# A change to a kernel

A Trainium2 kernel in raw Bass. Each change is traced through the code before it is run; then its result is given, and at the end why.

## The reference

~~~python
import numpy as np
import jax
import jax.numpy as jnp
def _softmax(x, axis=-1):
    return jax.nn.softmax(x, axis=axis)
def _gelu(x):
    return jax.nn.gelu(x, approximate=True)
def _silu(x):
    return jax.nn.silu(x)
def _sigmoid(x):
    return jax.nn.sigmoid(x)
def _layernorm(x, axis=-1, eps=1e-05):
    m = jnp.mean(x, axis=axis, keepdims=True)
    v = jnp.var(x, axis=axis, keepdims=True)
    return (x - m) / jnp.sqrt(v + eps)
def _scatter_add(tgt, idx, src, axis=0):
    return tgt.at[idx].add(src)
def _segment_sum(src, seg, n):
    return jax.ops.segment_sum(src, seg, n)
kernel_name = 'mk_cond_resid_d2_seqx_r4_e851e7'
def setup_inputs(seed: int=0):
    np.random.seed(seed)
    _w = jnp.asarray
    def _rec_inputs():
        import jax
        import jax.numpy as jnp
        _rk = jax.random.key(seed)
        x = -0.0002928 + 1 * jax.random.normal(jax.random.fold_in(_rk, 1), (32, 256, 256), jnp.float32)
        _lenS = 256 - jax.random.randint(jax.random.fold_in(_rk, 7), (32,), 0, max(1, 256 // 4) + 1, jnp.int32)
        _lenS2 = 256 - jax.random.randint(jax.random.fold_in(_rk, 8), (32,), 0, max(1, 256 // 4) + 1, jnp.int32)
        cond_1024 = 0.0061147 + 1.02565 * jax.random.normal(jax.random.fold_in(_rk, 11), (32, 256), jnp.float32)
        return (x, cond_1024)
    x, cond_1024 = _rec_inputs()
    def _L0_cond_setup():
        import jax, jax.numpy as jnp
        import numpy as np
        D, HS, HE, E, K = (256, 512, 256, 8, 2)
        B, T = (4, 256)
        N_SHARED = 1
        key = jax.random.key(seed)
        ks = jax.random.split(key, 9)
        g = lambda k, shape, s: jax.random.normal(k, shape, jnp.float32) * s
        return {'x': g(ks[0], (B, T, D), 1.0), 't_emb': g(ks[1], (B, D), 1.0), 'router_W': g(ks[2], (2 * D, E), 0.01), 'router_bias': jnp.zeros((E,), jnp.float32), 'w1': g(ks[3], (D, HS), 0.02), 'w3': g(ks[4], (D, HS), 0.02), 'w2': g(ks[5], (HS, D), 0.02), 'W1e': g(ks[6], (E, D, HE), 0.02), 'W2e': g(ks[7], (E, HE, D), 0.02)}
    _L0_cond_all = _L0_cond_setup()
    _L0_cond_in = {k: v for k, v in _L0_cond_all.items() if k in ('router_W', 'router_bias', 'w1', 'w3', 'w2', 'W1e', 'W2e')}
    del _L0_cond_all
    def _L1_cond_setup():
        import jax, jax.numpy as jnp
        import numpy as np
        LATENT = 256
        key = jax.random.key(seed)
        k1, k2, k3, k4 = jax.random.split(key, 4)
        B, T, D = (64, 128, LATENT)
        h_t = jax.random.normal(k1, (B, D), dtype=jnp.float32)
        z = jax.random.normal(k2, (B, T, D), dtype=jnp.float32)
        bound = 1.0 / np.sqrt(2 * D)
        W = jax.random.uniform(k3, (D, 2 * D), minval=-bound, maxval=bound, dtype=jnp.float32)
        b = jax.random.uniform(k4, (D,), minval=-bound, maxval=bound, dtype=jnp.float32)
        alpha = jnp.full((D,), 0.1, dtype=jnp.float32)
        return {'h_t': h_t, 'z': z, 'W': W, 'b': b, 'alpha': alpha}
    _L1_cond_all = _L1_cond_setup()
    _L1_cond_in = {k: v for k, v in _L1_cond_all.items() if k in ('W', 'b', 'alpha')}
    del _L1_cond_all
    return {'x': x, 'cond_1024': cond_1024, 'L0_cond_router_W': _L0_cond_in['router_W'], 'L0_cond_router_bias': _L0_cond_in['router_bias'], 'L0_cond_w1': _L0_cond_in['w1'], 'L0_cond_w3': _L0_cond_in['w3'], 'L0_cond_w2': _L0_cond_in['w2'], 'L0_cond_W1e': _L0_cond_in['W1e'], 'L0_cond_W2e': _L0_cond_in['W2e'], 'L1_cond_W': _L1_cond_in['W'], 'L1_cond_b': _L1_cond_in['b'], 'L1_cond_alpha': _L1_cond_in['alpha']}
def reference(x, cond_1024, L0_cond_router_W, L0_cond_router_bias, L0_cond_w1, L0_cond_w3, L0_cond_w2, L0_cond_W1e, L0_cond_W2e, L1_cond_W, L1_cond_b, L1_cond_alpha):
    import jax
    import jax.numpy as jnp
    def _L0_cond_ref(x, t_emb, router_W, router_bias, w1, w3, w2, W1e, W2e):
        import jax, jax.numpy as jnp
        import numpy as np
        D, HS, HE, E, K = (256, 512, 256, 8, 2)
        B, T = (4, 256)
        N_SHARED = 1
        Bb, Tt, C = x.shape
        xf = x.reshape(-1, C)
        tf = jnp.broadcast_to(t_emb[:, None, :], (Bb, Tt, C)).reshape(-1, C)
        N = xf.shape[0]
        shared = jax.nn.silu(xf @ w1) * (xf @ w3) @ w2
        s = jax.nn.sigmoid((jnp.concatenate([xf, tf], axis=-1) @ router_W).astype(jnp.float32))
        sel_scores = s + router_bias
        _, topk_idx = jax.lax.top_k(sel_scores, K)
        s_sel = jnp.take_along_axis(s, topk_idx, axis=1)
        denom = s_sel.sum(axis=1, keepdims=True)
        gates = jnp.where(denom > 1e-09, s_sel / (denom + 1e-09), 1.0 / K).astype(x.dtype)
        combine = jnp.zeros((N, E), x.dtype).at[jnp.arange(N)[:, None], topk_idx].add(gates)
        h = jax.nn.gelu(jnp.einsum('nc,ech->enh', xf, W1e), approximate=False)
        y = jnp.einsum('enh,ehc->enc', h, W2e)
        routed = jnp.einsum('ne,enc->nc', combine, y)
        return ((shared + routed) / (N_SHARED + K)).reshape(Bb, Tt, C)
    def _L1_cond_ref(h_t, z, W, b, alpha):
        import jax, jax.numpy as jnp
        import numpy as np
        LATENT = 256
        D = h_t.shape[-1]
        Wh = W[:, :D]
        Wz = W[:, D:]
        leak = 1.0 - alpha
        def step(h, z_t):
            gate = jax.nn.sigmoid(h @ Wh.T + z_t @ Wz.T + b)
            h_new = jnp.tanh(h * leak + gate * z_t)
            return (h_new, h_new)
        _, hs = jax.lax.scan(step, h_t, jnp.swapaxes(z, 0, 1))
        return jnp.swapaxes(hs, 0, 1)
    x = x + _L0_cond_ref(x, cond_1024, L0_cond_router_W, L0_cond_router_bias, L0_cond_w1, L0_cond_w3, L0_cond_w2, L0_cond_W1e, L0_cond_W2e)
    x = x + _L1_cond_ref(cond_1024, x, L1_cond_W, L1_cond_b, L1_cond_alpha)
    return x
_drawn_inputs = setup_inputs
def setup_inputs(seed=0):
    import zlib
    import numpy as np
    out = dict(_drawn_inputs(seed))
    spreads = {'L0_cond_router_bias': (0.0, 0.548), 'L1_cond_alpha': (0.10000000149011612, 0.6)}
    factors = {'L0_cond_router_W': 7.679,
     'L0_cond_w1': 7.038,
     'L0_cond_w3': 6.938,
     'L0_cond_w2': 6.949,
     'L0_cond_W1e': 4.391,
     'L0_cond_W2e': 4.18,
     'L1_cond_b': 47.419}
    for name, (base, spread) in spreads.items():
        noise = np.random.default_rng([zlib.crc32(name.encode()), seed]).standard_normal(out[name].shape)
        drawn = base * np.exp(spread * noise) if base else spread * noise
        out[name] = jnp.asarray(drawn.astype(out[name].dtype))
    for name, factor in factors.items():
        out[name] = (out[name] * factor).astype(out[name].dtype)
    return out
~~~

## The kernel

This version passes the check below. Parts that the changes do not touch are left out, as marked.

~~~python
from contextlib import ExitStack
from itertools import count
import concourse.bass as bass
from concourse import mybir
F32 = mybir.dt.float32
F16 = mybir.dt.float16
I32 = mybir.dt.int32
ALU = mybir.AluOpType
ACT = mybir.ActivationFunctionType
AX_X = mybir.AxisListType.X
P = 128
TOPK = 2
# ... lines 13 to 54 left out
LOGITS_UNIT = [2, 9, 34, 56, 90, 111]
# ... lines 56 to 451 left out
SPARE = [MISC[_u] for _u in sorted(MISC)]
# ... lines 453 to 457 left out
N_ROUTE_LINKS = 11
MASK_LINK = 5
N_PLACE_LINKS = 11
SLOT_LINK = 10
OWNER_LINK = 9
def moe_gated_recurrence(nc, x, cond, router_w, router_b, w1, w3, w2, w1e, w2e, gate_w, gate_b, alpha, out):
    NB, T, C = x.shape
    E, _, HE = w1e.shape
    HS = w1.shape[1]
    KC = C // P
    TT = P // NB
    NJ = max(SECTIONS)
    TG = GROUP * TT
    G = TG * NB
    HALF = TG // 2
    COLS = KC * NB
    MID = HS // P
    NPAIR = max(PAIRS)
    NT = 2 * NPAIR
    NSTEP = T
    TS = 3 * HALF
    assert KC == 2 and HE == 2 * P and MID == 4 and E == 8 and TILE0[NS] * TT == T and GROUP == MID
    assert all(j % GROUP == 0 and (j * P * TOPK + E * (P - 1)) // P <= 2 * (j + 4) - 1 for j in SECTIONS)
    WUP = 64.0
    UP = 0.5 * WUP
    WDN = 64.0
    KEEP = 128.0
    HALVED = 0.5 / KEEP
    WSH = KEEP / (N_SHARED + TOPK)
    SHARE = 1.0 / ((N_SHARED + TOPK) * WDN)
    x_slots = [nc.dram_tensor(f"x_slots_{n}", [NT * P, 2 * C], F16).ap() for n in ("even", "odd")]
    y_slots = [nc.dram_tensor(f"y_slots_{n}", [NT * P, C], F32).ap() for n in ("even", "odd")]
    x_in = x.rearrange("b (q t j) c -> q b t (j c)", t=TT, j=GROUP)
    out_v = out.rearrange("b (a t j) c -> a b t (j c)", t=TT, j=2)
    with ExitStack() as ctx:
        def sb(name, shape, dt=F32):
            return ctx.enter_context(nc.sbuf_tensor(name, shape, dt))
        def sem(name):
            return ctx.enter_context(nc.semaphore(name))
        bank = [ctx.enter_context(nc.psum_tensor(f"bank{i}", [P, 512], F32)) for i in range(8)]
        up_ps = bank[0:2]
        down_ps = bank[2]
        turn3 = bank[0:3]
        y_ps = bank[3:5]
        gate_ps = bank[5:7]
        spare = bank[7]
        HL = ("high", "low")
        w1e_s = [[[sb(f"w1e_{h}_{k}{m}", [P, E, P], F16) for m in range(HE // P)] for k in range(KC)] for h in HL]
        w2e_s = [[sb(f"w2e_{h}_{k}", [P, E, C], F16) for k in range(HE // P)] for h in HL]
        w13_s = [sb(f"w13_{h}", [P, 2, KC, HS], F16) for h in HL]
        w2_s = [sb(f"w2_{h}", [P, MID, C], F16) for h in HL]
        gwt = [sb(f"gwt_{h}", [P, 2 * KC, C], F16) for h in HL]
        rw = sb("rw", [P, 2 * KC, E])
        rwx = [sb(f"rwx_{h}", [P, KC, E], F16) for h in HL]
        gb = sb("gb", [P, C], F16)
        al = sb("al", [P, KC])
        leak = sb("leak", [P, KC])
        leak_all = sb("leak_all", [P, KC, NB])
        ident = sb("ident", [P, P])
        ident_keep = sb("ident_keep", [P, P])
        below = sb("below", [P, P], F16)
        ones16 = sb("ones16", [P, P], F16)
        cond_t = sb("cond_t", [P, KC, NB, TT])
        cond_lg = sb("cond_lg", [P, E])
        rbias = sb("rbias", [P, E])
        zeros = sb("zeros", [P, 4 * C], F16)
        zero2 = sb("zero2", [P, 2])
# ... lines 525 to 565 left out
        owner_c = sb("owner_c", [P, NT])
        owner = sb("owner", [P, 2, NPAIR], I32)
        slot = sb("slot", [P, NJ, E])
        slot_up = sb("slot_up", [P, NJ, E])
        slot_dn = sb("slot_dn", [P, NJ, E])
        top_slot = sb("top_slot", [P, NJ])
        low_slot = sb("low_slot", [P, NJ])
        is_top, is_low, gate_top, gate_low = part_a, part_b, slot, smask
        where = sb("where", [P, 3, NJ, TOPK], I32)
        gate2 = sb("gate2", [P, 3, NJ, TOPK])
        NIN = 4
        xe = sb("xe", [P, NIN, 2, KC, 2 * P], F16)
        full32 = sb("full32", [P, 2, 512])
        NR = 4
        hid = [sb(f"hid_{h}", [P, NR, 512], F16) for h in HL]
        NYS = 3
        y_pair = sb("y_pair", [P, NYS, 2 * C])
        NYG = 2 * GROUP
        y_got = sb("y_got", [P, NYG, TOPK, C])
        x_res = sb("x_res", [P, GROUP, C])
        r_part = sb("r_part", [P, 2, C])
        r_sum = sb("r_sum", [P, GROUP, C])
        gb_in, gb_full, cond_in = r_sum[0:2, 0], r_sum[0:2, 1], r_sum[0:NB, 2]
        NZQ = 6
        zq = sb("zq", [P, NZQ, TG, KC, NB])
        kept = sb("kept", [P, 2, KC, NB])
        taken = sb("taken", [P, 2, KC, NB])
        NZS = 3
        zs = [sb(f"zs_{h}", [P, NZS, HALF, KC, NB], F16) for h in HL]
        hist = sb("hist", [P, TS, KC, NB])
        hs = [sb(f"hs_{h}", [P, 2, KC, NB], F16) for h in HL]
        th = sb("th", [P, 2, KC, NB])
        pre = sb("pre", [P, 2, KC, NB])
        o_ch = sb("o_ch", [P, KC, 2, NB, TT])
        o_tok = sb("o_tok", [P, 2, 2, C])
        NSTAGE = 4
        gb_hi, gb_lo, gb_lo2 = (zs[0][0:2, i].rearrange("p t k b -> p (t k b)")[:, 0:C] for i in range(3))
        NW = 4 * C
        stage = y_got[:].rearrange("p j i c -> p (j i c)").rearrange("p (n w) -> p n w", n=NSTAGE)
        gw = hist[:].rearrange("p t k b -> p (t k b)")[:, 0:KC * 2 * C].rearrange("p (k c) -> p k c", k=KC)
        s_x = [sem(f"s_x{i}") for i in range(NXT)]
        s_xs = [sem(f"s_xs{i}") for i in range(NXP)]
        s_res = sem("s_res")
        s_rw = sem("s_rw")
        s_rbias = sem("s_rbias")
        s_small = sem("s_small")
        s_cond = sem("s_cond")
        s_gw = sem("s_gw")
        s_stage = [sem(f"s_stage{i}") for i in range(NSTAGE)]
        s_ident = sem("s_ident")
        s_zero0 = sem("s_zero0")
        s_zero = [sem(f"s_cleared{i}") for i in range(4)]
        s_const = sem("s_const")
        s_convhi = sem("s_convhi")
        s_conv = sem("s_conv")
        s_turn0 = sem("s_turn0")
        s_gwhi = sem("s_gwhi")
        s_gwlo = sem("s_gwlo")
        s_condt = sem("s_condt")
        s_clg_ps = sem("s_clg_ps")
        s_xin = [sem(f"s_xin{i}") for i in range(NIN)]
        s_up = sem("s_up")
        s_su = sem("s_su")
        s_prod = sem("s_prod")
        s_hi = sem("s_hi")
        s_lo = sem("s_lo")
        s_down = sem("s_down")
# ... lines 633 to 669 left out
        s_out = [sem(f"s_out{i}") for i in range(4)]
# ... lines 671 to 676 left out
        def released(eng, what, part):
            at = SPARE.index((what, part))
            if at == 0:
                return
            what, part = SPARE[at - 1]
            if what == OUT:
                eng.wait_ge(s_otok, part + 1)
            elif what == LOGITS:
                eng.wait_ge(s_lg, part + 1)
            elif what == SUM:
                eng.wait_ge(s_z, part[0] * KC + part[1] + 1)
            else:
                eng.wait_ge(s_rk, part + 1)
# ... lines 690 to 710 left out
        def after_shared(eng, u, at):
            last = UNITS[u.i - u.run - 1]
            use = max(v for v in range(2 * last.run + 2) if v % 3 == at)
# ... lines 714 to 719 left out
        def shared_free(eng, u, i):
            use, first = 2 * u.run + i, u.i - u.run
            if use < 3 and first == 0:
                return
            if use < 2:
                eng.wait_ge(s_hi, first - 1 + use)
# ... lines 726 to 749 left out
        def conv_parts(key):
# ... lines 751 to 755 left out
            if kind == "w2e":
                k, part = divmod(i, 2)
                some = slice(part * (E // 2), (part + 1) * (E // 2))
                src = w2e[some, k * P:(k + 1) * P, :].rearrange("e p c -> p e c")
                return src, [w[k][:, some].rearrange("p e c -> p (e c)") for w in w2e_s], 1, E // 2, C
# ... lines 761 to 775 left out
        def by_token(bank):
            return bank[:].rearrange("p (j b t) -> p t j b", b=NB, t=TT)
        def flat3(ap):
            return ap.rearrange("p k b -> p (k b)")
        def gate_sums(s):
            at_col = (s % HALF) * COLS
            return gate_ps[(s // HALF) % 2][:, at_col:at_col + COLS]
        def z_of(c):
            return zq[:, c // 2 % NZQ, (c % 2) * HALF:(c % 2 + 1) * HALF]
        block = ctx.enter_context(nc.Block())
        @block.sync
        def _(sp):
            def load_x(q):
                if q >= NXT:
                    tokens_free(sp, q - NXT)
                sp.dma_start(x_tok[:, q % NXT].rearrange("p j c -> p (j c)"), x_in[q]).then_inc(s_x[q % NXT], 16)
            def load_res(q):
                if q > 0:
                    sp.wait_ge(s_r, q * GROUP)
                sp.dma_start(x_res[:].rearrange("p j c -> p (j c)"), x_in[q]).then_inc(s_res, 16)
            def turn_x(q, tiles=(0, 1, 2, 3)):
                if q >= NXS:
                    sp.wait_ge(s_up, FIRST_SHARED[q - NXS] + MID)
                for i in range(2):
                    if 2 * i in tiles:
                        sp.wait_ge(s_xlo, 2 * q + i + 1)
                    for j in (2 * i, 2 * i + 1) if 2 * i in tiles else ():
                        sp.dma_start_transpose(xs[:, q % NXS].rearrange("p h k s -> p (h k) s")[:, :, j * P:(j + 1) * P],
                                               halves(q)[:, j].rearrange("p h c -> p (h c)")).then_inc(s_xs[q % NXP], 16)
            def load_weight(n):
                src, _, a, k, w = conv_parts(CONV[n])
                if n >= NSTAGE:
                    sp.wait_ge(s_conv, n - NSTAGE + 1)
                dst = stage[:, n % NSTAGE, 0:a * k * w]
                if a == 1:
                    sp.dma_start(dst.rearrange("p (k w) -> p k w", k=k), src).then_inc(s_stage[n % NSTAGE], 16)
                else:
                    sp.dma_start(dst.rearrange("p (a k w) -> p a k w", a=a, k=k), src
                                 ).then_inc(s_stage[n % NSTAGE], 16)
            def load_pair(n, p):
                nth = PAIR0[n] + p
                if nth >= NIN:
                    sp.wait_ge(s_up, PAIR_UNIT[nth - NIN] + 1)
                rows = P if p == PAIRS[n] - 1 else 2 * P
                sp.dma_start_transpose(xe[:, nth % NIN].rearrange("p h k s -> p (h k) s")[:, :, 0:rows],
                                       x_slots[n % 2][2 * p * P:2 * p * P + rows, :]).then_inc(s_xin[nth % NIN], 16)
            def first_pairs(n):
                scattered(sp, n)
                for p in range(NIN):
                    load_pair(n, p)
            def store(c):
                sp.wait_ge(s_otok, c + 1)
                sp.dma_start(out_v[c], o_tok[:, c % 2].rearrange("p j c -> p (j c)")).then_inc(s_out[c % 4], 16)
            def store_pair(u):
                if u.k == 0 and u.n >= 2:
                    sp.wait_ge(s_r, TILE0[u.n - 1])
                sp.wait_ge(s_ev, u.nth + 1)
                n_rows = tiles_of(u) * P
                sp.dma_start(y_slots[u.n % 2][2 * u.k * P:2 * u.k * P + n_rows, :].rearrange("(i p) c -> p i c", p=P),
                             y_pair[:, u.nth % NYS, 0:tiles_of(u) * C].rearrange("p (i c) -> p i c", c=C)
                             ).then_inc(s_yw[u.nth % NYS], 16)
            def prepare(at):
                for q in range(NXT, N_GROUPS):
                    for i in range(2):
                        if PREP_UNIT[q] + i == at:
                            if q >= N_TURN:
                                turn_x(q, (2 * i, 2 * i + 1))
                            if i == 1 and q + NXT < N_GROUPS:
                                load_x(q + NXT)
            def body(u):
                for q in range(N_GROUPS):
                    if u.i == FINISH[q] - 2:
                        load_res(q)
                if u.kind == EXPERT and u.k + NIN < PAIRS[u.n]:
                    load_pair(u.n, u.k + NIN)
                elif u.kind == EXPERT and u.n + 1 < NS and follows(u.n + 1):
                    if u.k + NIN == PAIRS[u.n]:
                        scattered(sp, u.n + 1)
                    load_pair(u.n + 1, u.k + NIN - PAIRS[u.n])
                done = units_at(u.i - DOWN_LAG, EXPERT)
                if done and (u.kind == EXPERT or u.run == 0):
                    store_pair(done)
                    if u.kind == SHARED:
                        store_pair(units_at(u.i - 1, EXPERT))
                prepare(u.i)
                for n in range(NSTAGE + N_SHARED_CONV, len(CONV)):
                    if CONV_SLOT[n - NSTAGE] + 1 == u.i:
                        load_weight(n)
                if MISC.get(u.i, (None,))[0] == OUT:
                    store(MISC[u.i][1])
                for n in range(NS):
                    if u.i + NEXT_LEAD == FIRST_PAIR[n] and not follows(n):
                        first_pairs(n)
            for q in range(NXT):
                load_x(q)
            sp.wait_ge(s_x[1], 16)
            for n in range(N_ACT_LOADS, NSTAGE):
                load_weight(n)
            for k in range(KC):
                sp.dma_start(al[:, k:k + 1], alpha.rearrange("(k p a) -> k p a", p=P, a=1)[k]).then_inc(s_small, 16)
            sp.dma_start(gb_in[:], gate_b.rearrange("(a c) -> a c", a=1).broadcast_to([2, C])).then_inc(s_small, 16)
            sp.dma_start(gw, gate_w.rearrange("(k p) c -> p k c", p=P)).then_inc(s_gw, 16)
            for n in range(NSTAGE, NSTAGE + N_SHARED_CONV):
                load_weight(n)
            for u in UNITS:
                body(u)
            for part in range(4):
                sp.wait_ge(s_out[part], 16 * (NSTEP // HALF // 4))
        @block.gpsimd
        def _(pool):
            nc.gpsimd.memset(zeros[:], 0.0).then_inc(s_zero0, 1)
            nc.gpsimd.memset(zero2[:], 0.0).then_inc(s_zero0, 1)
            nc.gpsimd.memset(ident[:], 0.0).then_inc(s_ident, 1)
            nc.gpsimd.memset(below[:], 1.0).then_inc(s_ident, 1)
            nc.gpsimd.memset(ident_keep[:], 0.0).then_inc(s_ident, 1)
            pool.wait_ge(s_ident, 3)
            nc.gpsimd.affine_select(out=ident[:], in_=ident[:], compare_op=ALU.not_equal, fill=1.0,
                                    base=0, pattern=[[-1, P]], channel_multiplier=1).then_inc(s_ident, 1)
            nc.gpsimd.affine_select(out=below[:], in_=below[:], compare_op=ALU.is_gt, fill=0.0,
                                    base=0, pattern=[[1, P]], channel_multiplier=-1).then_inc(s_ident, 1)
            nc.gpsimd.affine_select(out=ident_keep[:], in_=ident_keep[:], compare_op=ALU.not_equal, fill=KEEP,
                                    base=0, pattern=[[-1, P]], channel_multiplier=1).then_inc(s_ident, 1)
            pool.iota(full_at[:], pattern=[[P, NJ]], base=0, channel_multiplier=0,
                      allow_small_or_imprecise_dtypes=True).then_inc(s_ident, 1)
            pool.iota(tile_no[:], pattern=[[1, NT]], base=0, channel_multiplier=0,
                      allow_small_or_imprecise_dtypes=True).then_inc(s_ident, 1)
            cleared = {}
            def clear_slots(at, par, first, last):
                cleared[at] = first < last
                if first < last:
                    pool.dma_start(x_slots[par][2 * first * P:2 * last * P, :].rearrange("(a p i) c -> p a (i c)", p=P, i=2),
                                   zeros[:].rearrange("p (a c) -> p a c", a=1).broadcast_to([P, last - first, 4 * C])
                                   ).then_inc(s_zero[at], 16)
            pool.wait_ge(s_conv, N_ACT_LOADS)
            pool.wait_ge(s_zero0, 2)
            clear_slots(0, 0, 0, PAIRS[0])
            passed = [0]
            def pass_fence():
                passed[0] += 1
                if passed[0] > 1:
                    pool.wait_ge(s_fence, passed[0] - 1)
                nc.gpsimd.tensor_tensor(fence_pool[:], zero2[:, 0:1], zero2[:, 1:2], ALU.mult).then_inc(s_fence, 1)
            def at_slots(n, j, k):
                return bass.IndirectOffsetOnAxis(ap=where[:, n % 3, j, k:k + 1], axis=0)
            def third(first, i):
                if i % 3 == 0:
                    pool.wait_ge(s_down, first + i // 3 - DOWN_LAG)
                elif i % 3 == 2:
                    pool.wait_ge(s_up, first + i // 3 + 1)
            def half(first, i):
                if i % 2 == 0:
                    pool.wait_ge(s_down, first + i // 2 - DOWN_LAG)
                else:
                    pool.wait_ge(s_up, first + i // 2 + 1)
            def after_step(steps, n, j, k):
                if n in steps and steps[n][j * TOPK + k] >= 0:
                    pool.wait_ge(s_step, steps[n][j * TOPK + k] + 1)
            def scatter(n, j):
                if j == 0:
                    pool.wait_ge(s_xlo, TILE0[n + 1] // 2)
                    pool.wait_ge(s_chain, n * N_PLACE_LINKS + SLOT_LINK)
                    if n < 4 and cleared[n]:
                        pool.wait_ge(s_zero[n], 16)
# ... lines 939 to 966 left out
            def body(u):
                paced = False
                for n in range(NS):
                    for at, steps, transfer in ((SCATTER_AT, SCATTER_STEP, scatter), (GATHER_AT, GATHER_STEP, gather)):
                        for j in range(SECTIONS[n]):
                            if at[n][j] == u.i:
# ... lines 973 to 980 left out
                    clear_slots(3, 1, PAIRS[1], NPAIR)
            for u in UNITS:
                body(u)
        @block.scalar
        def _(act):
            act.dma_start(cond_in[:], cond).then_inc(s_cond, 16)
            act.dma_start(rw[:], router_w.rearrange("(k p) e -> p k e", p=P)).then_inc(s_rw, 16)
            nc.scalar.preload_act_table(ACT.Sigmoid)
            act.dma_start(rbias[:], router_b.rearrange("(a e) -> a e", a=1).broadcast_to([P, E])
                          ).then_inc(s_rbias, 16)
            for n in range(N_ACT_LOADS):
                src, _, a, k, w = conv_parts(CONV[n])
                act.dma_start(stage[:, n].rearrange("p (k w) -> p k w", k=k), src).then_inc(s_stage[n], 16)
            def x_high(q, i):
                if i == 0:
                    act.wait_ge(s_x[q % NXT], (q // NXT + 1) * 16)
                    halves_free(act, q)
                nc.scalar.activation(halves(q)[:, 2 * i:2 * i + 2, 0, :], x_tok[:, q % NXT, 2 * i:2 * i + 2, :],
                                     ACT.Copy, scale=0.5).then_inc(s_xhi, 1)
            def turn_high(q):
                act.wait_ge(s_turnx, q + 1)
                for k in range(KC):
                    nc.scalar.activation(xs[:, q, 0, k, :], turn_banks(q)[k][:], ACT.Copy, scale=0.5).then_inc(s_xshi, 1)
            def act_sigmoid(n):
                J = SECTIONS[n]
                act.wait_ge(s_lg, n + 1)
                if n > 0:
                    act.wait_ge(s_comb, n)
                nc.scalar.activation(sg[:, 0:J], lg[:, 0:J], ACT.Sigmoid).then_inc(s_sg, 1)
                nc.scalar.preload_act_table(ACT.Gelu if UNITS[LOGITS_UNIT[n] + 2].kind == EXPERT else ACT.Silu)
            def act_out(c):
                act.wait_ge(s_turno, c + 1)
                if c >= 2:
                    act.wait_ge(s_out[(c - 2) % 4], ((c - 2) // 4 + 1) * 16)
                nc.scalar.activation(o_tok[:, c % 2].rearrange("p j c -> p (j c)"),
                                     spare[:], ACT.Copy).then_inc(s_otok, 1)
            def gelu_full(u):
                act.wait_ge(s_up, u.i + 1)
                nc.scalar.activation(full32[:, u.i % 2, 0:hidden(u)], up_bank(u)[:, 0:hidden(u)], ACT.Gelu, scale=1.0 / UP)
            def gelu_high(u):
                nc.scalar.activation(hid[0][:, u.i % NR, 0:hidden(u)], up_bank(u)[:, 0:hidden(u)], ACT.Gelu, scale=1.0 / UP
                                     ).then_inc(s_hi, 1)
            def result(u):
                act.wait_ge(s_down, u.i + 1)
                if u.nth >= NYS:
                    act.wait_ge(s_yw[u.nth % NYS], u.nth // NYS * 16)
                some = slice(0, tiles_of(u) * C)
                nc.scalar.activation(y_pair[:, u.nth % NYS, some], down_bank(u)[:, some], ACT.Copy).then_inc(s_ev, 1)
            def silu(u):
                act.wait_ge(s_up, u.i + 1)
                if u.i >= 2:
                    act.wait_ge(s_lo, u.i - 1)
                nc.scalar.activation(full32[:, u.i % 2], shared_bank(u, 0)[:], ACT.Silu, scale=1.0 / UP).then_inc(s_su, 1)
            def shared_high(u):
                act.wait_ge(s_prod, u.nth + 1)
                nc.scalar.activation(hid[0][:, u.i % NR], full32[:, u.i % 2], ACT.Copy).then_inc(s_hi, 1)
            def act_residual(q, gap):
                if q > 0 and not AHEAD[q] and AHEAD[q - 1]:
                    act.wait_ge(s_z, q * KC)
                if q >= NZQ:
                    act.wait_ge(s_och, 2 * (q - NZQ) + 2)
                if not AHEAD[q]:
                    act.wait_ge(s_y, q + 1)
                else:
                    act.wait_ge(s_down, FIRST_SHARED[q] + MID)
                for kc in range(KC):
                    if kc > 0:
                        gap()
                    nc.scalar.activation(by_step(zq[:, q % NZQ, :, kc, :]), by_token(y_ps[kc]),
                                         ACT.Copy, scale=HALVED).then_inc(s_part if AHEAD[q] else s_z, 1)
            def act_z(c):
                act.wait_ge(s_z, (c // 2 + 1) * KC)
                if c >= NZS:
                    act.wait_ge(s_step, (c - NZS) * HALF + 1)
                nc.scalar.activation(flat(zs[0][:, c % NZS]), flat(z_of(c)), ACT.Copy).then_inc(s_zhi, 1)
# ... lines 1056 to 1059 left out
            def act_h(s):
                act.wait_ge(s_pre, s + 1)
                if s >= TS and s % HALF == 0:
                    act.wait_ge(s_och, (s - TS) // HALF + 1)
                src = flat3(pre[:, s % 2])
                nc.scalar.activation(flat3(hs[0][:, s % 2]), src, ACT.Tanh).then_inc(s_hhi, 1)
                nc.scalar.activation(flat3(hist[:, s % TS]), src, ACT.Tanh).then_inc(s_h, 1)
            def prepare(at, i):
                for q in range(N_GROUPS):
                    if PREP_UNIT[q] == at:
# ... lines 1070 to 1131 left out
            def recurrence_setup():
# ... lines 1133 to 1137 left out
                nc.scalar.activation(hist[:, TS - 1], cond_t[:, :, :, 0], ACT.Copy).then_inc(s_h, 1)
# ... lines 1139 to 1154 left out
        def _(dve):
            done = [0]
            def link(ins):
                done[0] += 1
                ins.then_inc(s_const, 1)
# ... lines 1160 to 1177 left out
            def chain(s, g, steps, first, last, gap):
                for n in range(first, last + 1):
                    if n > first:
# ... lines 1181 to 1183 left out
                    for i in steps[n]:
                        ins = i()
                    if n < len(steps) - 1:
                        ins.then_inc(s, 1)
                return ins
# ... lines 1189 to 1210 left out
            def route(n, first, last, gap):
                if first == 0:
# ... lines 1213 to 1217 left out
                ins = chain(s_route, n, steps, first, last, gap)
                if last == N_ROUTE_LINKS:
                    ins.then_inc(s_comb, 1)
# ... lines 1221 to 1256 left out
            def place(n, first, last, gap):
                J = SECTIONS[n]
                if first == 0:
# ... lines 1260 to 1263 left out
                ins = chain(s_chain, n, place_steps(n), first, last, gap)
                if last == N_PLACE - 1:
                    ins.then_inc(s_placed, 1)
# ... lines 1267 to 1271 left out
            def low(u):
                dve.wait_ge(s_hi, u.i + 1)
                some = slice(0, hidden(u))
                dve.tensor_tensor(hid[1][:, u.i % NR, some], full32[:, u.i % 2, some], hid[0][:, u.i % NR, some],
                                  ALU.subtract).then_inc(s_lo, 1)
            def gated(q, i, gap):
                n = section_of(q * GROUP)
                tile = q * GROUP + i
                j, at = tile - TILE0[n], tile % NYG
# ... lines 1281 to 1286 left out
                dve.wait_ge(s_got[at], (tile // NYG + 1) * (16 * TOPK))
                dve.scalar_tensor_tensor(r_part[:, i % 2], y_got[:, at, 0], gate2[:, n % 3, j, 0:1], x_res[:, i],
# ... lines 1289 to 1291 left out
                dve.scalar_tensor_tensor(r_sum[:, i], y_got[:, at, 1], gate2[:, n % 3, j, 1:2], r_part[:, i % 2],
                                         ALU.mult, ALU.add).then_inc(s_r, 1)
            def add_part(q, kc):
                ahead = sum(AHEAD[:q + 1])
                if kc == 0:
# ... lines 1297 to 1302 left out
                part = by_step(zq[:, q % NZQ, :, kc, :])
                dve.scalar_tensor_tensor(part, by_token(spare), 0.5, part,
                                         ALU.mult, ALU.add).then_inc(s_z, 1)
            def low_z(c):
                dve.wait_ge(s_zhi, c + 1)
                dve.tensor_tensor(flat(zs[1][:, c % NZS]), flat(z_of(c)), flat(zs[0][:, c % NZS]), ALU.subtract
                                  ).then_inc(s_zlo, 1)
            def rec_kept(s):
                dve.tensor_tensor(flat3(kept[:, s % 2]), flat3(hist[:, (s - 1) % TS]), flat3(leak_all[:]), ALU.mult
                                  ).then_inc(s_mixed, 1)
            def rec_pre(s):
                if s == 0:
                    rec_kept(0)
                dve.wait_ge(s_th, s + 1)
                dve.scalar_tensor_tensor(flat3(taken[:, s % 2]), flat3(th[:, s % 2]), 1.0,
                                         flat3(z_of(s // HALF)[:, s % HALF]), ALU.add, ALU.mult).then_inc(s_mixed, 1)
                dve.wait_ge(s_mixed, 2 * s + 2)
                dve.tensor_tensor(flat3(pre[:, s % 2]), flat3(taken[:, s % 2]), flat3(kept[:, s % 2]), ALU.add
                                  ).then_inc(s_pre, 1)
            def rec_low(s):
                dve.wait_ge(s_h, s + 2)
                dve.tensor_tensor(flat3(hs[1][:, s % 2]), flat3(hist[:, s % TS]), flat3(hs[0][:, s % 2]),
                                  ALU.subtract).then_inc(s_hlo, 1)
                if s + 1 < NSTEP:
                    rec_kept(s + 1)
            def out_channels(c, gap):
                dve.wait_ge(s_h, (c + 1) * HALF + 1)
                if c > 0:
                    dve.wait_ge(s_turno, c)
                some = slice(c * HALF % TS, c * HALF % TS + HALF)
                for kc in range(KC):
                    if kc > 0:
                        gap()
                    ins = dve.scalar_tensor_tensor(o_ch[:, kc].rearrange("p j b t -> p t j b"),
                                                   z_of(c)[:, :, kc, :].rearrange("p (t j) b -> p t j b", j=2), 2.0,
                                                   hist[:, some, kc, :].rearrange("p (t j) b -> p t j b", j=2),
                                                   ALU.mult, ALU.add)
                ins.then_inc(s_och, 1)
            def first_section(u, where, gap):
                at = 3 * (u.i - LOGITS_UNIT[0]) + where
                ranked = 3 * RANKS_AFTER[0] + 2
                for part in range(4):
                    if at == part + 3:
                        if part == 0:
                            dve.wait_ge(s_rbias, 16)
                            dve.wait_ge(s_ident, 8)
                        route(0, 3 * part, 3 * part + 2, gap)
                    if at == ranked + part:
                        place(0, 3 * part, 3 * part + 2, gap)
            def prepare(at, i):
                for q in range(N_GROUPS):
                    if PREP_UNIT[q] == at:
                        low_x(q, i)
            def body(u):
                at = count()
                def gap():
                    for what, s in DVE_AT.get((u.i, next(at)), ()):
                        if what == MIX:
                            rec_pre(s)
                        elif what == REST:
                            rec_low(s)
                        else:
                            low_z(s)
                before = units_at(u.i - 1, SHARED)
                if before and u.kind != SHARED:
                    low(before)
                for q in TURN_UNIT:
                    if u.i == TURN_UNIT[q]:
                        turn_low(q)
# ... lines 1372 to 1378 left out
                for q in range(N_GROUPS):
# ... lines 1380 to 1384 left out
                    for kc in range(KC):
                        if AHEAD[q] and u.i == SUM_AT[q][kc]:
                            add_part(q, kc)
# ... lines 1388 to 1399 left out
                for n in range(NS):
# ... lines 1401 to 1403 left out
                    if n > 0:
                        parts, links = (3, N_PLACE // 3) if n < 2 else (2, N_PLACE // 2)
                        for part in range(parts):
                            if since == part + 1:
                                route(n, part * links, (part + 1) * links - 1, gap)
                            if since == RANKS_AFTER[n] + part + (n < 2):
                                place(n, part * links, (part + 1) * links - 1, gap)
# ... lines 1411 to 1425 left out
            def constants():
# ... lines 1427 to 1429 left out
                for k in range(KC):
                    link(dve.tensor_scalar(leak_all[:, k], ones16[:, 0:NB], leak[:, k:k + 1], None, ALU.mult))
# ... lines 1432 to 1437 left out
            def recurrence_setup():
# ... lines 1439 to 1444 left out
                dve.tensor_tensor(flat3(hs[1][:, 1]), flat3(hist[:, TS - 1]), flat3(hs[0][:, 1]),
# ... lines 1446 to 1448 left out
            for part in scan:
                link(dve.memset(part[:, 0:E], 0.0))
            link(dve.memset(ones16[:], 1.0))
            dve.wait_ge(s_clg_ps, 1)
            for t in range(TT):
                ins = dve.tensor_copy(cond_t[:, :, :, t], bank[0][:, 0:COLS].rearrange("p (k b) -> p k b", k=KC))
            ins.then_inc(s_condt, 1)
# ... lines 1456 to 1472 left out
        def _(pe):
# ... lines 1474 to 1484 left out
            def load_experts(n, first, last):
                pe.wait_ge(s_chain, n * N_PLACE_LINKS + OWNER_LINK)
                _, pairs_of = nc.values_load_multi_w_load_instructions(
                    owner[0:1, n % 2, first:last], engines=(mybir.EngineType.PE,), min_val=0, max_val=E * E - 1,
                    skip_runtime_bounds_check_because="both owners are clamped to 0..E-1 where they are made")
                for p in range(first, last):
                    owners[n, p] = pairs_of[p - first]
# ... lines 1492 to 1555 left out
            def down_shared(u, gap):
# ... lines 1557 to 1565 left out
                for kc in range(KC):
                    for n, (a, c) in enumerate(PASSES):
                        last = mm(y_ps[kc][:], w2_s[a][:, m, kc * P:(kc + 1) * P], hid[c][:, u.i % NR], m == 0 and n == 0, False)
                        if n < 2:
                            gap()
                    if kc < KC - 1:
                        gap()
                last.then_inc(s_down, 1)
            def add_routed(q, gap):
                for j in range(GROUP):
                    pe.wait_ge(s_r, q * GROUP + j + 1)
                    for kc in range(KC):
                        last = mm(y_ps[kc][:, j * P:(j + 1) * P],
                                  r_sum[:, j, kc * P:(kc + 1) * P], ident_keep[:], False, j == GROUP - 1)
# ... lines 1580 to 1582 left out
            def sum_routed(q, kc, gap):
                for j in range(GROUP):
                    if j > 0:
                        gap()
                    if kc == 0:
                        pe.wait_ge(s_r, q * GROUP + j + 1)
                    last = pe.transpose(spare[:, j * P:(j + 1) * P], r_sum[:, j, kc * P:(kc + 1) * P], ident[:])
                last.then_inc(s_half if kc == 0 else s_y, 1)
            def gate_fill(part):
                c, jc = divmod(part, KC)
                ones_all = ones16[:, 0:NB].rearrange("p (a b) -> p a b", a=1).broadcast_to([P, HALF, NB])
# ... lines 1594 to 1596 left out
                if c >= 2 and jc == 0:
                    pe.wait_ge(s_th, (c - 1) * HALF)
# ... lines 1599 to 1601 left out
                dst = gate_ps[c % 2][:].rearrange("p (t k b) -> p t k b", k=KC, b=NB)[:, :, jc, :]
# ... lines 1603 to 1605 left out
            def gate_part(s, c, weights, ready):
                pe.wait_ge(ready, s + 1)
                for jc in range(KC):
                    for a in weights:
                        for k in range(KC):
                            last = mm(gate_sums(s)[:, jc * NB:(jc + 1) * NB], gwt[a][:, k, jc * P:(jc + 1) * P],
                                      hs[c][:, (s - 1) % 2, k, :], False, False)
                return last
            def gate_high(s):
                gate_part(s, 0, (0, 1), s_hhi)
            def gate_step(s):
                gate_part(s, 1, (0,), s_hlo).then_inc(s_step, 1)
            def misc(what, part, gap):
                released(pe, what, part)
                if what == LOGITS:
                    for q in range(TILE0[part] // GROUP, TILE0[part + 1] // GROUP):
                        turned(pe, q)
                    for j in range(SECTIONS[part]):
                        q, i = divmod(TILE0[part] + j, GROUP)
                        last = pairs(spare[:, j * E:(j + 1) * E],
                                     lambda a, k: xs[:, q % NXS, a, k, i * P:(i + 1) * P],
                                     lambda c, k: rwx[c][:, k, :], True, True, range(KC))
                    last.then_inc(s_lgps, 1)
                elif what == RANKS:
                    J = SECTIONS[part]
                    pe.wait_ge(s_route, part * N_ROUTE_LINKS + MASK_LINK)
                    chosen = mask16[:, 0:J].rearrange("p j e -> p (j e)")
                    mm(spare[:, 0:J * E], below[:], chosen, True, False)
                    for d in range(1, J):
                        mm(spare[:, d * E:J * E], ones16[:], chosen[:, 0:(J - d) * E], False, False)
                    for j in range(J):
                        last = mm(spare[:, J * E:J * E + E], ones16[:], mask16[:, j, :], False, j == J - 1)
                    last.then_inc(s_rkps, 1)
                elif what == SUM:
                    sum_routed(*part, gap)
                else:
                    pe.wait_ge(s_och, part + 1)
                    for j in range(2):
                        for kc in range(KC):
                            last = pe.transpose(spare[:, j * C + kc * P:j * C + (kc + 1) * P],
                                                o_ch[:, kc, j].rearrange("p b t -> p (b t)"),
                                                ident[:])
                    last.then_inc(s_turno, 1)
            def body(u):
                place = count()
                def gap():
                    for what, s in PE_AT.get((u.i, next(place)), ()):
                        if what == FILL:
                            gate_fill(s)
                        elif what == HIGH:
                            gate_high(s)
                        else:
                            gate_step(s)
                for q in TURN_UNIT:
                    if u.i == TURN_UNIT[q]:
                        turn_tokens(q)
                pair_down, shared_down = units_at(u.i - DOWN_LAG, EXPERT), units_at(u.i - DOWN_LAG, SHARED)
                if shared_down and u.kind != SHARED:
                    down_shared(shared_down, gap)
                gap()
                if u.kind == EXPERT:
                    if u.k == 0:
                        part_experts(u.n, 0)
                    expert_unit(u, pair_down, gap)
                elif u.kind == SHARED:
                    if u.run == 0 and pair_down:
                        expert_unit(None, pair_down, gap)
                    up_shared(u, gap)
                if u.i in MISC:
                    misc(*MISC[u.i], gap)
                gap()
                if u.kind == SHARED:
                    if shared_down:
                        down_shared(shared_down, gap)
# ... lines 1680 to 1707 left out
            for k in range(KC):
                last = pe.transpose(bank[0][:, k * NB:(k + 1) * NB], cond_in[:, k * P:(k + 1) * P],
                                    ident[0:NB, 0:NB])
# ... lines 1711 to 1743 left out
~~~

## The check

Each version is built for the chip and then run in the instruction-level simulator with its race detector on. The run must end, and the outputs must be finite and agree with the reference within bounds. A version can fail by a data race, a semaphore race, a deadlock, NaN or inf, wrong values, a read of memory that it has not written, or a refusal by the build. The simulator fills memory that was never written with NaN and refuses most reads of bytes that still belong to an earlier tile. The race detector takes semaphore waits and drains, with what follows from them, as order. Queue order serves between TensorE's matmuls and transposes, except in the row-tile case below; on another engine it does not order a compute instruction's write after an earlier compute instruction's read, whatever the distance. It also counts as data races, when nothing orders them, two engines on one PSUM bank and 32-partition quadrant, reads included; two matmuls from different row tiles of one tiling mode into one bank and quadrant; and two Pool instructions in which different Q7 cores both read or both write the same 16 partitions, the cores being counted from each operand's start partition. A wait on an engine's compute instruction covers its earlier compute instructions. Most reads of SBUF or PSUM bytes last written under another tensor's name are refused, padding included.

## Change 1, to the kernel above

~~~diff
--- before.py
+++ after.py
@@ -901,8 +901,8 @@
                       allow_small_or_imprecise_dtypes=True).then_inc(s_ident, 1)
             cleared = {}
             def clear_slots(at, par, first, last):
-                cleared[at] = first < last
-                if first < last:
+                cleared[at] = False
+                if cleared[at]:
                     pool.dma_start(x_slots[par][2 * first * P:2 * last * P, :].rearrange("(a p i) c -> p a (i c)", p=P, i=2),
                                    zeros[:].rearrange("p (a c) -> p a c", a=1).broadcast_to([P, last - first, 4 * C])
                                    ).then_inc(s_zero[at], 16)
~~~

### Trace

1. Inventory. The single hunk alters `clear_slots` in the Pool block: `cleared[at]` becomes the constant `False`, and the `if` that encloses the `pool.dma_start` tests that constant. It touches the DRAM buffers `x_slots[0]` and `x_slots[1]` ([NT*P, 2*C] F16), the source `zeros`, the semaphores `s_zero[0..3]`, and the dictionary `cleared`. No shape changes.

2. What the call did. `clear_slots(0, 0, 0, PAIRS[0])` wrote zeros to rows 0 to 256*PAIRS[0] of `x_slots[0]`. The visible `clear_slots(3, 1, PAIRS[1], NPAIR)` would do the rest of the odd buffer, and only if `PAIRS[1]` is below `NPAIR`. The calls between lie in left-out lines, but they go through the same function. After the change none issues a DMA, so `s_zero[at]` stays at 0 everywhere.

3. Does a wait on `s_zero` now hang? The printed wait is in `scatter`: `if n < 4 and cleared[n]: pool.wait_ge(s_zero[n], 16)`. `cleared[n]` is False for each call made, so the wait is not emitted. The dictionary still receives its keys, so no KeyError comes from this line. Any other use of `s_zero` would be in left-out lines; none is printed. The printed code gives no deadlock.

4. Does anything lose an order? The removed DMA was a writer of `x_slots`, ordered before the scatter by the removed wait. Writer and wait go together, so no pair of accesses is left unordered. `zeros` keeps its memset and `s_zero0` reaches 2 as before, so `pool.wait_ge(s_zero0, 2)` passes. `pool.wait_ge(s_conv, N_ACT_LOADS)` also stays satisfiable.

5. Who else writes `x_slots`? The scatter does, through `IndirectOffsetOnAxis(ap=where[:, n % 3, j, k:k + 1], axis=0)`: one row per token of tile j and per choice k. Section 0 has J = SECTIONS[0] tiles, hence J * 128 * 2 rows written, which is 2J tiles' worth of rows. No other printed line writes the buffer, and `x_slots` is a plain internal `nc.dram_tensor` without input contents.

6. Who reads it? `load_pair(n, p)` on SP transposes `x_slots[n % 2][2 * p * P:2 * p * P + rows, :]` into `xe`, with `rows = P if p == PAIRS[n] - 1 else 2 * P`. All pairs 0 to PAIRS[n]-1 are read: `first_pairs` takes the first four and `body` takes `u.k + NIN < PAIRS[u.n]`. The count is static and does not depend on how many tokens an expert got.

7. Do the reads cover rows that nobody wrote? The assertion bounds `(j * P * TOPK + E * (P - 1)) // P <= 2 * (j + 4) - 1`: each expert's rows are rounded up to a tile, and 2(j+4)-1 tiles have to hold them. `PAIRS` itself is defined in left-out lines, but that bound matches j+4 pairs with a half last one. With J = 4 as an example, 8 * 128 = 1024 rows are written and 15 * 128 = 1920 are read, so 896 rows have no writer. Even with fewer pairs, a set of eight routed counts that are all multiples of 128 would be needed to leave no gap, which random routing does not give.

8. Could an earlier section have filled them? Section 0 is the first user of the even buffer and section 1 of the odd one. For n >= 2 some stale finite rows would remain, but the first reads of sections 0 and 1 come earlier. The fault is met at the first pair that contains a padding row, or at the tail tiles of section 0 at the latest.

9. Would the garbage reach the outputs? Padding rows become columns of `xe`, then columns of the up projection and of `hid`, then rows of `y_pair` and `y_slots`. A matmul computes `lhsT.T @ rhs`, so each slot stays its own column or row, and the gather is driven by `where`, which names real slots. The final output would probably be finite and right. That does not close the question: the transpose itself reads never-written DRAM, filled with NaN, and that read is a failure of the check. The NaN would next be seen in TensorE operands and in GELU results.

10. Is the DMA transpose otherwise unaltered? Its shape, dtype and semaphore `s_xin` are as before; `scattered(sp, n)` waits only for the scatters, which do not cover padding rows.

11. Weighing. No hang and no race follows from the printed lines. The certain fault is the first `load_pair` of sections 0 or 1 reading slot rows that no scatter fills and that nothing zeroes any more. It comes before any NaN result on the way, so a read of unwritten memory ranks first and NaN second. The forecast is a failure by an unwritten read.

Verdict before the run: it reads memory that it has not written, or goes out of bounds (chance of passing: 7 in 100).

### Result

The version produced NaN or inf.

~~~text
NonfiniteError: x_slots_even has 37376 nan elements, 28.515625%
~~~

## Why change 1 failed

Another version passed the same check. Against the failing version (the hunks that bear on the fault; 7 others are left out):

~~~diff
--- before.py
+++ after.py
@@ -901,8 +902,8 @@
                       allow_small_or_imprecise_dtypes=True).then_inc(s_ident, 1)
             cleared = {}
             def clear_slots(at, par, first, last):
-                cleared[at] = False
-                if cleared[at]:
+                cleared[at] = first < last
+                if first < last:
                     pool.dma_start(x_slots[par][2 * first * P:2 * last * P, :].rearrange("(a p i) c -> p a (i c)", p=P, i=2),
                                    zeros[:].rearrange("p (a c) -> p a c", a=1).broadcast_to([P, last - first, 4 * C])
                                    ).then_inc(s_zero[at], 16)
~~~

`clear_slots` now sets `cleared[at] = False` and tests it, so no zeroing DMA is issued, and `if n < 4 and cleared[n]` drops the wait with it. The scatter writes only the rows named by `where`, while `load_pair` transposes whole blocks, `x_slots[n % 2][2 * p * P:2 * p * P + rows, :]`. Padding rows between the experts' parts keep the simulator's NaN fill.

The message fits one full pair read: 37376 / 0.28515625 = 131072 = 256 rows × 512 (`2 * C`), and 37376 / 512 = 73 rows. So 73 of 256 rows had no writer. The refused access is likely a `load_pair` transpose. The rule, that unwritten memory is NaN, comes from the check; the message shows it reported as a nonfinite value.

The lines `cleared[at] = first < last` and `if first < last:` restore both the zero writes and the `s_zero` wait before `scatter`. That cures the fault, because the padding becomes defined. In the passing kernel the same lines protected these reads.

On a chip (not run) the padding would hold leftover bytes. A matmul computes `lhsT.T @ rhs`, so a slot that is never contracted over stays its own column or row, and the gather is driven by `where`. The outputs are therefore likely unharmed and only the checker objects. `expert_unit` and the gather body are left out.

The trace in hindsight. The cause was right, but not the predicted kind of report. Steps 5 to 8 decided it: whole-block reads over rows that no scatter fills.

Step 11 is false in "a read of unwritten memory ranks first and NaN second": the message is a NonfiniteError naming `x_slots_even`, so the unwritten rows were reported as NaN. Step 9 errs the same way in "The NaN would next be seen in TensorE operands": it was seen in `x_slots_even` itself.

Step 7 recounts correctly: 2040 // 128 = 15 tiles, 1920 - 1024 = 896. Its `J = 4` and its reading of `PAIRS` rest on left-out lines. The result settles that the padding is read, 73 rows in the reported block. It shows no hang before that read.

To carry over. When a change removes the clearing of a buffer that is filled by a data-dependent scatter and read in whole blocks, count the rows read against the rows written. In this simulator a DMA read of the gap can be reported as NaN in the source buffer, before any compute uses it.
